# A change to a kernel

A Trainium2 kernel in raw Bass. Each change is traced through the code before it is run; then its result is given, and at the end why.

## The inputs

From the reference program:

~~~python
kernel_name = 'mk_adaln_d1_jaxref_r4_8ba7d6'
~~~

The reference program's inputs, by name, type and shape:

~~~text
L0_attn_x: float32 [1, 4096, 256]
L0_attn_Wq: float32 [256, 256]
L0_attn_Wk: float32 [256, 256]
L0_attn_Wv: float32 [256, 256]
L0_attn_Wo: float32 [256, 256]
L0_ffn_ln_scale: float32 [256]
L0_ffn_ln_bias: float32 [256]
L0_ffn_attn_w: float32 [256, 256]
L0_ffn_attn_b: float32 [256]
L0_ffn_gate_w: float32 [8, 256]
L0_ffn_w1: float32 [8, 256, 1024]
L0_ffn_b1: float32 [8, 1024]
L0_ffn_w2: float32 [8, 1024, 256]
L0_ffn_b2: float32 [8, 256]
L0_ffn_next_w: float32 [256, 256]
L0_ffn_next_b: float32 [256]
L0_c: float32 [1, 256]
L0_wmod: float32 [256, 1536]
~~~

## The kernel

This version passes the check below. Parts that the changes do not touch are left out, as marked.

~~~python
from contextlib import ExitStack
import numpy as np
import concourse.bass as bass
from concourse import mybir
from concourse.alu_op_type import AluOpType as ALU
F32 = mybir.dt.float32
BF16 = mybir.dt.bfloat16
F32R = mybir.dt.float32r
ACT = mybir.ActivationFunctionType
AX_X = mybir.AxisListType.X
P = 128
S = 4096
D = 256
HEADS = 16
HD = D // HEADS
QUADS = 4
JH = HEADS // QUADS
CW = 512
CHUNKS = S // CW
TILES = CW // P
HALF = D // P
PARTS = 2
Q_PART = (0, 1, 0)
# ... lines 24 to 26 left out
KROWS = len(Q_PART) * HD
RT = 64
RTILES = P // RT
# ... lines 30 to 35 stand in the diff
SPREADS = 16 * RTILES * TILES
VW = HD + 1
EXPERTS = 8
HID = 1024
HK = HID // P
K_HALVES = (slice(0, HK // 2), slice(HK // 2, HK))
NEG = -3.0e38
EPS = 1e-5
FREE = 1
TASKS = [(g, c) for g in range(QUADS) for c in range(CHUNKS)]
# ... lines 46 to 48 left out
LAST_OF_QUAD = [LAST[CHUNKS * (g + 1) - 1] for g in range(QUADS)]
UNITS = [(n, t, kc, b) for n, (g, c) in enumerate(TASKS) for kc in range(c + 1) for t in range(TILES)
         for b in range(JP)]
# ... lines 52 to 54 left out
KRING = 14
QRING = 6
PROBS = 4
# ... lines 58 to 70 left out
def plan():
    pe_order, act_order, dve_order, sp_order = [], [], [], []
    pe = act = dve = 0.0
    mode = "pair"
    free = {b: 0.0 for b in BANKS}
    reader = {b: None for b in BANKS}
    exp_end, pv_end, rows, main_end = {}, {}, {}, {}
# ... lines 78 to 133 left out
        after = read_by(banks) if banks else None
# ... lines 135 to 212 left out
def build(nc, x, wqk, wvT, woT, lnsb, attnT, attnb, w1, b1, w2, b2, nextT, nextb, cvec, wmod,
          rope, ident, halves, later, ownrows, out):
    parts = nc.dram_tensor("parts_scratch", [PARTS, 2, HD // 2, 2 * JH, QUADS, S], F32, kind="Internal").ap()
    with ExitStack() as whole:
        def sem(name):
            return whole.enter_context(nc.semaphore(name))
        def keep(name, shape, dt=F32):
            return whole.enter_context(nc.sbuf_tensor(name, shape, dt))
# ... lines 221 to 228 left out
        project(nc, sem, bank, whole, dict(
            x=x, wqk=wqk, wvT=wvT, woT=woT, cvec=cvec, wmod=wmod, rope=rope, ident=ident, parts=parts,
            id_f=id_f, mod_bc=mod_bc, mod_col=mod_col, wo_g=wo_g, att_o=att_o, halves=halves, later=later,
            ownrows=ownrows))
# ... lines 233 to 235 left out
def begin(engine, *semaphores):
    for s in semaphores:
        engine.sem_inc(s, FREE)
def alone(engine, passed):
    engine.sem_inc(passed, 1)
# ... lines 241 to 247 left out
def project_block(nc, sem, bank, ctx, a, v_all):
    def sb(name, shape, dt=F32):
        return ctx.enter_context(nc.sbuf_tensor(name, shape, dt))
# ... lines 251 to 263 left out
    xs = sb("xs", [P, 2, TILES, D])
    stats = sb("stats", [P, 2, TILES, 6])
# ... lines 266 to 271 stand in the diff
    qk = sb("qk", [P, 2, 2, CW])
    rot = sb("rot", [P, 2, 2, 2, CW])
    rest = sb("rest", [P, 2, 2, 2, CW])
    pp = [sb(f"p{n + 1}", [P, 2, 2, CW], F32R) for n in range(PARTS)]
    passed_dve, passed_pool, passed_sp = sem("passed_dve"), sem("passed_pool"), sem("passed_sp")
# ... lines 277 to 279 left out
    mod_ps, mod_ev, gate_st, wo_rdy, const_p = sem("mod_ps"), sem("mod_ev"), sem("gate_st"), sem("wo_rdy"), sem("const_p")
    x_in = [sem("x_in0"), sem("x_in1")]
# ... lines 282 to 287 stand in the diff
    cos_done, sin_done, rot_done = sem("cos_done"), sem("sin_done"), sem("rot_done")
    p1_done, p2_done = sem("p1_done"), sem("p2_done")
# ... lines 290 to 292 left out
    def slots(engine, slot):
# ... lines 294 to 297 left out
        for c in range(5, CHUNKS + 1):
            slot(0, c)
    with nc.Block() as block:
        @block.sync
        def _(sp):
            begin(sp, *stored)
            def load_x(i, off):
                if off >= 2:
                    sp.wait_ge(xn_done, TILES * (i * 2 + off - 1))
                    alone(sp, passed_sp)
                sp.dma_start(xs[:, off % 2, :, :],
# ... lines 309 to 317 left out
            def store(i, off, n):
                done = (p1_done, p2_done)[n]
                sp.wait_ge(done, (FREE if n == 1 else 0) + 2 * (i * 2 + off) + 2)
                alone(sp, passed_sp)
                for z in range(2):
                    rows = slice(z * P // 2, (z + 1) * P // 2)
                    for eo in range(2):
                        sp.dma_start(a["parts"][n, eo, :, :, 2 * z:2 * z + 2, bass.ds((i * 2 + off) * CW, CW)]
                                     .rearrange("d h b s -> (d h) b s"),
                                     pp[n][rows, eo, :, :].bitcast(F32)).then_inc(stored[n], 16)
# ... lines 328 to 339 left out
            def slot(i, off):
# ... lines 341 to 344 left out
                if off + 3 < CHUNKS:
# ... lines 346 to 350 left out
            for n in range(PARTS):
                sp.wait_ge(stored[n], FREE + 16 * STORES * CHUNKS)
        @block.gpsimd
        def _(pool):
# ... lines 355 to 357 left out
            def inverse_std(i, off):
                pool.wait_ge(mv_done, TILES * (i * 2 + off + 1))
                if off >= 2:
                    pool.wait_ge(xn_done, TILES * (i * 2 + off - 1))
# ... lines 362 to 370 stand in the diff
                if off:
                    pool.wait_ge(rot_done, 2 * (i * 2 + off - 1))
                for eo in range(2):
                    pool.wait_ge(qk_ev, 2 * (i * 2 + off) + eo + 1)
                    nc.gpsimd.tensor_tensor(rest[:, par, eo, :, :], qk[:, eo, :, :],
                                            cs[:, par, 1:2, :].broadcast_to([P, 2, CW]), ALU.mult)\
                        .then_inc(sin_done, 1)
            def slot(i, off):
                if off < CHUNKS:
                    by_sin(i, off)
                if off + 2 < CHUNKS:
# ... lines 382 to 387 left out
        def _(dve):
            begin(dve, p2_done)
            def moments(i, off):
                par = off % 2
                dve.wait_ge(x_in[par], 16 * (i + off // 2 + 1))
                for t in range(TILES):
# ... lines 394 to 409 stand in the diff
                if off:
                    dve.wait_ge(p2_done, FREE + 2 * (i * 2 + off - 1))
                for eo in range(2):
                    dve.wait_ge(qk_ev, 2 * (i * 2 + off) + eo + 1)
                    nc.vector.tensor_tensor(rot[:, par, eo, :, :], qk[:, eo, :, :],
                                            cs[:, par, 0:1, :].broadcast_to([P, 2, CW]), ALU.mult)\
                        .then_inc(cos_done, 1)
            def rotate(i, off):
                par = off % 2
                dve.wait_ge(sin_done, 2 * (i * 2 + off) + 2)
                dve.wait_ge(cos_done, 2 * (i * 2 + off) + 2)
                for eo in range(2):
                    nc.vector.tensor_tensor(rot[:, par, eo, :, :], rot[:, par, eo, :, :], rest[:, par, 1 - eo, :, :],
                                            ALU.subtract if eo == 0 else ALU.add).then_inc(rot_done, 1)
            def cut(i, off):
                par = off % 2
                dve.wait_ge(rot_done, 2 * (i * 2 + off) + 2)
                dve.wait_ge(stored[1], FREE + 16 * STORES * (i * 2 + off))
                for eo in range(2):
                    dve.wait_ge(p1_done, 2 * (i * 2 + off) + eo + 1)
                    nc.vector.tensor_tensor(pp[1][:, eo, :, :], rot[:, par, eo, :, :], pp[0][:, eo, :, :].bitcast(F32),
                                            ALU.subtract).then_inc(p2_done, 1)
            def modulation():
# ... lines 433 to 441 left out
                for n, k in enumerate((2, 5)):
                    gate = a["mod_bc"][:, k * D:(k + 1) * D]
                    nc.vector.tensor_scalar(gate_s[:, n, :], gate, 0.0, 2.0, ALU.is_ge, ALU.mult).then_inc(gate_st, 1)
                    nc.vector.scalar_tensor_tensor(out=gate_m[:, n, :], in0=gate, scalar=-1.0, in1=gate,
                                                   op0=ALU.mult, op1=ALU.max).then_inc(gate_st, 1)
# ... lines 447 to 450 left out
                for n, k in enumerate((2, 5)):
                    nc.vector.scalar_tensor_tensor(out=a["mod_bc"][:, k * D:(k + 1) * D], in0=gate_s[:, n, :],
                                                   scalar=-1.0, in1=gate_m[:, n, :], op0=ALU.add, op1=ALU.mult)\
                        .then_inc(gate_st, 1)
                dve.wait_ge(gate_st, 8)
                for h in range(HALF):
                    nc.vector.tensor_tensor(a["wo_g"][:, h, :], w_o[:, h, :], a["mod_bc"][:, 2 * D:3 * D], ALU.mult)\
# ... lines 458 to 461 left out
            dve.wait_ge(silu_s, 1)
            nc.vector.reciprocal(c_exp[:, :], c_inv[:, :]).then_inc(silu_s, 1)
# ... lines 464 to 470 stand in the diff
                                        None, ALU.add).then_inc(mod_ev, 1)
            dve.wait_ge(silu_s, 3)
            dve.wait_ge(ones_set, 1)
            for h in range(HALF):
                nc.vector.tensor_scalar(c_wide[:, h, :], ones[:, :], c_silu[:, h:h + 1], None, ALU.mult)\
                    .then_inc(silu_s, 1)
# ... lines 477 to 484 stand in the diff
                    moments(i, off + 2)
                if off:
# ... lines 487 to 490 left out
            modulation()
        @block.scalar
# ... lines 493 to 498 stand in the diff
                    act.wait_ge(v_ps, TILES * (i * 2 + off - 1))
                for h in range(HALF):
                    act.wait_ge(hT_ps, HALF * (i * 2 + off) + h + 1)
                    nc.scalar.activation(hT[:, off % 2, h, :], bank(T_BANKS[h]), ACT.Identity,
                                         bias=a["mod_col"][:, h:h + 1], scale=a["mod_col"][:, 2 + h:3 + h])\
# ... lines 504 to 512 left out
            def take_v(i, off):
                for t in range(TILES):
                    act.wait_ge(v_ps, TILES * (i * 2 + off) + t - t % 2 + 2)
                    nc.scalar.activation(
                        v_all[:, :, bass.ds((i * 2 + off) * TILES + t, 1), :, 0:HD]
                        .rearrange("p g o j d -> p g (o j) d"),
                        bank(V_BANKS[t // 2])[:, (t % 2) * D:(t % 2 + 1) * D]
                        .rearrange("p (g j d) -> p g j d", g=QUADS, j=JH), ACT.Copy).then_inc(v_ev, 1)
            def part1(i, off):
                act.wait_ge(stored[0], FREE + 16 * STORES * (i * 2 + off))
                act.wait_ge(p2_done, FREE + 2 * (i * 2 + off))
                for eo in range(2):
# ... lines 525 to 530 stand in the diff
                    take_qk(i, off)
                if off + 1 < CHUNKS:
                    modulate(i, off + 1)
                if off < CHUNKS:
# ... lines 535 to 538 left out
        def _(pe):
# ... lines 540 to 548 left out
            def turn(i, off):
                pe.wait_ge(xn_done, TILES * (i * 2 + off + 1))
                if off:
                    pe.wait_ge(hT_ev, HALF * (i * 2 + off))
                for h in range(HALF):
# ... lines 554 to 556 left out
                    mm.then_inc(hT_ps, 1)
# ... lines 558 to 591 left out
            pe.wait_ge(hT_ev, HALF * CHUNKS)
# ... lines 593 to 597 left out
            pe.wait_ge(qk_ev, 2 * CHUNKS)
            mod_columns(((2, 3), (3, 4)))
def attend_block(nc, sem, bank, ctx, a, v_all):
    def sb(name, shape, dt=F32):
        return ctx.enter_context(nc.sbuf_tensor(name, shape, dt))
    k_aug = sb("k_aug", [P, JP, KRING, CW], F32R)
    q_aug = sb("q_aug", [P, QRING, JP, CW], F32R)
    prob = sb("prob", [P, PROBS, JH, CW])
    o_sb = sb("o_sb", [P, 2, CW])
    id_h = sb("id_h", [P, RTILES, P], F32R)
    later_h = sb("later_h", [P, RTILES, P], F32R)
    mx = sb("mx", [P, QRING, RTILES, JP, TILES, CHUNKS])
    nm = sb("nm", [P, QRING, RTILES, JP, TILES])
# ... lines 611 to 618 stand in the diff
    score_done, most_done, turn_done, norm_done, pv_done = (sem("score_done"), sem("most_done"), sem("turn_done"),
                                                            sem("norm_done"), sem("pv_done"))
    act_read, dve_read = sem("act_read"), sem("dve_read")
    masks_cut = sem("masks_cut")
    nm_done, cut_done, linv_done = sem("nm_done"), sem("cut_done"), sem("linv_done")
# ... lines 624 to 630 stand in the diff
            def load_parts(to, heads, runs, g, c, done):
                rows = a["parts"][:, :, :, heads, g:g + 1, c * CW:(c + 1) * CW]\
                    .rearrange("n e d (b r) o s -> r (n e d) (b o) s", r=RTILES)
                for r in range(RTILES):
                    for block, part, blocks in runs:
                        first = r * RT + block * HD
                        sp.dma_start(to[first:first + blocks * HD].bitcast(F32), rows[r, part * HD:(part + blocks) * HD])\
                            .then_inc(done, 16)
            def load_keys(k):
# ... lines 640 to 645 stand in the diff
                load_parts(q_aug[:, n % QRING, :, :], slice(0, JH), Q_RUNS, *TASKS[n], q_in[n % QRING])
            def spread(n):
                sp.wait_ge(act_read, ACT_AT["turn", n, None])
                for r in range(RTILES):
                    rows = slice(r * RT + KROWS, r * RT + ROWS)
                    for t in range(TILES):
                        first = (t * RTILES + r) * MCOLS
                        sp.dma_start(q_aug[rows, n % QRING, :, t * P:(t + 1) * P].bitcast(F32),
# ... lines 654 to 669 stand in the diff
            for kind, n in SP_ORDER:
                if kind == "queries":
                    load_queries(n)
                elif kind == "keys":
                    load_keys(n)
# ... lines 675 to 681 stand in the diff
        @block.tensor
        def _(pe):
# ... lines 684 to 689 left out
            def scores(s, b, banks, after):
# ... lines 691 to 696 left out
                keys = k_aug[:, b, key_slot(n, kb // TILES)[0], kb % TILES * P:(kb % TILES + 1) * P]
                for r in range(RTILES):
                    rows = slice(r * RT, r * RT + ROWS)
                    mm = nc.tensor.matmul(bank(banks[r])[:, q0:CW], keys[rows], q_aug[rows, n % QRING, b, q0:CW],
# ... lines 701 to 711 left out
            def most(i, banks, after):
                n, t, kc, b = UNITS[i]
                width = unit_width(i)
                if t == 0 and b == 0:
                    slot, loaded = key_slot(n, kc)
                    pe.wait_ge(k_in[slot], loaded)
# ... lines 718 to 720 left out
                for r in range(RTILES):
                    rows = slice(r * RT, r * RT + KROWS)
# ... lines 723 to 746 left out
            def values(s):
# ... lines 748 to 753 left out
                for j in range(JH):
                    mm = nc.tensor.matmul(pv[32 * j:32 * j + VW, q0:CW], v_all[:, g, kb, j, :],
                                          prob[:, s % PROBS, j, q0:CW], start=(kb == 0), stop=(s == LAST[n]),
# ... lines 757 to 759 left out
            pe.wait_ge(pad_set, 1)
            pe.wait_ge(pv_zero, 1)
            for kind, i, b, banks, after in PE_ORDER:
# ... lines 763 to 770 stand in the diff
                elif kind == "turn":
                    turn(i, banks, after)
# ... lines 773 to 775 left out
        def _(act):
            def exponent(s, j, from_bank):
                q0 = CW - step_width(s)
# ... lines 779 to 781 left out
                nc.scalar.activation(prob[:, s % PROBS, j, q0:CW], bank(from_bank)[:, q0:CW], ACT.Exp,
                                     scale=float(HD) ** -0.5).then_inc(act_read, 1)
# ... lines 784 to 794 left out
            act.wait_ge(pv_zero, 1)
# ... lines 796 to 803 left out
        def _(dve):
            def most(i, r, from_bank):
                n, t, kc, b = UNITS[i]
                dve.wait_ge(most_done, RTILES * i + r + 1)
                nc.vector.tensor_reduce(mx[:, n % QRING, r, b, t, kc:kc + 1], bank(from_bank)[:, 0:unit_width(i)], AX_X,
                                        ALU.max).then_inc(dve_read, 1)
            def negate(n):
                c = TASKS[n][1]
                dve.wait_ge(dve_read, DVE_AT["most", LAST_UNIT[n], RTILES - 1])
# ... lines 813 to 815 left out
            def norm(n, from_bank):
# ... lines 817 to 821 left out
                nc.vector.tensor_tensor(
# ... lines 823 to 825 left out
                    ALU.mult).then_inc(dve_read, 1)
            nc.vector.memset(pv, 0.0).then_inc(pv_zero, 1)
# ... lines 828 to 835 left out
        def _(pool):
            nc.gpsimd.memset(nm_p[:, :, :].bitcast(F32), 0.0).then_inc(pad_set, 1)
            pool.wait_ge(pad_set, 1)
            pool.wait_ge(masks_in, 32)
# ... lines 840 to 843 left out
            def cut(n):
# ... lines 845 to 849 left out
                nc.gpsimd.tensor_tensor(lo, nm[:, n % QRING, :, :, :], hi.bitcast(F32), ALU.subtract).then_inc(cut_done, 1)
            for n in range(len(TASKS)):
                cut(n)
def feed(nc, sem, bank, a):
    with ExitStack() as ctx:
        x1 = ctx.enter_context(nc.sbuf_tensor("x1", [P, S // P, D], F32))
        xaT = a["att_o"][:, :, :].rearrange("p (c h t) d -> p c h (t d)", c=CHUNKS, h=HALF)
        def weights(name, shape, dt=F32):
            return ctx.enter_context(nc.sbuf_tensor(name, shape, dt))
# ... lines 859 to 863 left out
        with ExitStack() as mine:
            mix_block(nc, sem, bank, mine, a, x1, xaT, e)
        with ExitStack() as mine:
            expert_block(nc, sem, bank, mine, a, x1, xaT, e)
def mix_block(nc, sem, bank, ctx, a, x1, xaT, e):
    def sb(name, shape, dt=F32):
        return ctx.enter_context(nc.sbuf_tensor(name, shape, dt))
# ... lines 871 to 874 left out
    xs = sb("xs2", [P, 2, TILES, D])
    oc = sb("oc", [P, 2, TILES, D])
    oT = sb("oT", [P, 2, HALF, CW])
    stats = sb("stats2", [P, 2, 2, TILES, 6])
# ... lines 879 to 884 stand in the diff
    x3T = sb("x3T", [P, HALF, CW])
    passed_dve, passed_pool, passed_sp = sem("m_passed_dve"), sem("m_passed_pool"), sem("m_passed_sp")
    w_in, x_in, o_in = sem("m_w_in"), [sem("m_x_in0"), sem("m_x_in1")], [sem("m_o_in0"), sem("m_o_in1")]
    half_set = sem("m_half_set")
# ... lines 889 to 894 stand in the diff
    O_BANKS, H_BANKS, X3_BANKS, WO_BANKS = (0, 1), (2, 3), (4, 5), (6, 7)
    SLOTS = CHUNKS + 2
    def there(i, off):
        return not isinstance(i, int) or 0 <= off < CHUNKS
# ... lines 899 to 906 left out
    with nc.Block() as block:
        @block.sync
        def _(sp):
            def load_o(i, off):
                if off >= 2:
                    sp.wait_ge(oT_ps, HALF * (i * 2 + off - 1))
                    alone(sp, passed_sp)
                sp.dma_start(oc[:, off % 2, :, :], a["att_o"][:, bass.ds((i * 2 + off) * TILES, TILES), :])\
                    .then_inc(o_in[off % 2], 16)
            def load_x(i, off):
                if off >= 2:
                    sp.wait_ge(x1_done, FREE + 2 * (i * 2 + off - 1))
# ... lines 919 to 935 left out
            for par in range(2):
                sp.wait_ge(o_in[par], 16 * CHUNKS // 2)
                sp.wait_ge(x_in[par], 16 * CHUNKS // 2)
        @block.tensor
        def _(pe):
# ... lines 941 to 947 left out
            def turn_o(i, off):
# ... lines 949 to 951 left out
                if off >= 3:
                    pe.wait_ge(xa_done, FREE + HALF * (i * 2 + off - 3))
                turn(i, off, O_BANKS, oc[:, off % 2], oT_ps)
            def slot(i, off):
                if there(i, off):
                    pe.wait_ge(oT_ev, HALF * (i * 2 + off + 1))
                    pe.wait_ge(x1_done, FREE + 2 * (i * 2 + off))
# ... lines 959 to 966 left out
                if there(*back):
                    pe.wait_ge(xn_done[1], FREE + TILES * (i * 2 + off - 1))
                    pe.wait_ge(x3T_ev, FREE + HALF * (i * 2 + off - 2))
                    turn(*back, X3_BANKS, xn[:, 1, off % 2], x3_ps)
                if there(i, off + 1):
                    turn_o(i, off + 1)
                if there(i, off - 1):
# ... lines 974 to 976 left out
                    turn(i, off - 1, H_BANKS, h2[:, (off - 1) % 2], h2_ps)
                if there(*back):
                    pe.wait_ge(w_in, 48)
                    pe.wait_ge(x3T_ev, FREE + HALF * (i * 2 + off - 1))
                    if there(i, off + 1):
                        pe.wait_ge(oT_ev, HALF * (i * 2 + off + 2))
                    for m in range(HALF):
                        if not there(i, off + 1):
                            pe.wait_ge(xa_done, FREE + HALF * (off - 3) + m + 1)
# ... lines 986 to 988 left out
                        mm.then_inc(at_ps, 1)
            turn_o(0, 0)
# ... lines 991 to 997 stand in the diff
                for h in range(HALF):
                    act.wait_ge(oT_ps, HALF * (i * 2 + off) + h + 1)
                    nc.scalar.activation(oT[:, off % 2, h, :], bank(O_BANKS[h]), ACT.Copy).then_inc(oT_ev, 1)
            def slot(i, off):
                if there(i, off - 2):
                    act.wait_ge(at_ps, FREE + HALF * (i * 2 + off - 2))
                    for h in range(HALF):
                        act.wait_ge(x3_ps, FREE + HALF * (i * 2 + off - 2) + h + 1)
                        nc.scalar.activation(x3T[:, h, :], bank(X3_BANKS[h]), ACT.Identity,
                                             bias=ln_col[:, HALF + h:HALF + h + 1], scale=ln_col[:, h:h + 1])\
                            .then_inc(x3T_ev, 1)
                if there(i, off + 1):
                    take_o(i, off + 1)
                if there(i, off - 1):
                    if off >= 2:
                        act.wait_ge(xa_done, FREE + HALF * (i * 2 + off - 2))
                    for h in range(HALF):
# ... lines 1015 to 1020 stand in the diff
                        nc.scalar.activation(e["w1_p"][0][:, h, :], e["w1_s"][:, h, :], ACT.Copy).then_inc(e["w1_hi"], 1)
                if off == SLOTS - 3:
# ... lines 1023 to 1025 left out
                            .then_inc(e["w2_hi"], 1)
            take_o(0, 0)
            act.wait_ge(w_in, 48)
# ... lines 1029 to 1035 stand in the diff
                for t in range(TILES):
# ... lines 1037 to 1050 stand in the diff
                    dve.wait_ge(x_in[par], 16 * (i + off // 2 + 1))
                    for b in range(2):
                        dve.wait_ge(wo_ps, 2 * (i * 2 + off) + b + 1)
                        nc.vector.tensor_tensor(
                            x1[:, bass.ds((i * 2 + off) * TILES + 2 * b, 2), :],
                            bank(WO_BANKS[b]).rearrange("p (t d) -> p t d", t=2),
                            xs[:, par, 2 * b:2 * b + 2, :], ALU.add).then_inc(x1_done, 1)
                    dve.wait_ge(x1_done, FREE + 2 * (i * 2 + off) + 2)
                    alone(dve, passed_dve)
                    tile = lambda t: x1[:, bass.ds((i * 2 + off) * TILES + t, 1), :].rearrange("p o d -> p (o d)")
                    moments(0, i, off, tile)
# ... lines 1062 to 1075 stand in the diff
                        dve.wait_ge(at_ps, FREE + HALF * (i * 2 + off - 2) + m + 1)
                        nc.vector.scalar_tensor_tensor(
                            out=xaT[:, bass.ds(i * 2 + off - 2, 1), m, :].rearrange("p o s -> p (o s)"), in0=bank(O_BANKS[m]),
                            scalar=ab_col[:, m:m + 1], in1=h2T[:, par, m, :], op0=ALU.add, op1=ALU.add)\
                            .then_inc(xa_done, 1)
            slots(dve, slot)
        @block.gpsimd
        def _(pool):
            nc.gpsimd.memset(half_neg[:, :], -0.5).then_inc(half_set, 1)
            pool.wait_ge(half_set, 1)
            def inverse_std(k, i, off):
                par = off % 2
                pool.wait_ge(mv_done[k], TILES * (i * 2 + off + 1))
                if off >= 2 or (k == 1 and off >= 1):
                    pool.wait_ge(xn_done[k], (FREE if k else 0) + TILES * (i * 2 + off - 1))
# ... lines 1091 to 1099 stand in the diff
                    inverse_std(0, i, off)
                if there(i, off - 1):
                    inverse_std(1, i, off - 1)
                if there(i, off):
                    pool.wait_ge(xn_done[0], TILES * (i * 2 + off + 1))
                    if off >= 2:
                        pool.wait_ge(h2_ps, HALF * (i * 2 + off - 1))
                        pool.wait_ge(xn_done[1], FREE + TILES * (i * 2 + off - 1))
                    nc.gpsimd.tensor_tensor(
                        h2[:, par, :, :], xn[:, 0, par, :, :],
                        a["mod_bc"][:, 4 * D:5 * D].unsqueeze(1).broadcast_to([P, TILES, D]), ALU.mult).then_inc(scaled, 1)
                    pool.wait_ge(scaled, i * 2 + off + 1)
                    nc.gpsimd.tensor_tensor(
                        h2[:, par, :, :], h2[:, par, :, :],
                        a["mod_bc"][:, 3 * D:4 * D].unsqueeze(1).broadcast_to([P, TILES, D]), ALU.add).then_inc(h2_done, 1)
            slots(pool, slot)
            for h in range(HALF):
                pool.wait_ge(e["w1_hi"], h + 1)
                nc.gpsimd.tensor_tensor(e["w1_p"][1][:, h, :], e["w1_s"][:, h, :], e["w1_p"][0][:, h, :].bitcast(F32),
                                        ALU.subtract).then_inc(e["w1_lo"], 1)
            for n, ks in enumerate(K_HALVES):
                pool.wait_ge(e["w2_hi"], n + 1)
                nc.gpsimd.tensor_tensor(e["w2_p"][1][:, ks, :], e["w2_s"][:, ks, :], e["w2_p"][0][:, ks, :].bitcast(F32),
                                        ALU.subtract).then_inc(e["w2_lo"], 1)
def expert_block(nc, sem, bank, ctx, a, x1, xaT, early):
    def sb(name, shape, dt=F32):
        return ctx.enter_context(nc.sbuf_tensor(name, shape, dt))
# ... lines 1127 to 1143 left out
    passed_sp, passed_pool, passed_dve = sem("e_passed_sp"), sem("e_passed_pool"), sem("e_passed_dve")
# ... lines 1145 to 1164 left out
    with nc.Block() as block:
        @block.sync
        def _(sp):
# ... lines 1168 to 1192 left out
            def slot(i, off):
# ... lines 1194 to 1196 left out
                if off:
                    e = i * 2 + off - 1
                    for b in range(MB):
                        sp.wait_ge(y_done, FREE + 2 * e + b + 1)
# ... lines 1201 to 1206 left out
            sp.dma_start(nb_bc[:, :], a["nextb"].rearrange("(a n) -> a n", a=1).broadcast_to([P, D])).then_inc(w_in, 16)
            slots(sp, slot)
            for b in range(MB):
                sp.wait_ge(y_out[b], FREE + 16 * EXPERTS)
        @block.tensor
        def _(pe):
            def slot(i, off):
# ... lines 1214 to 1225 left out
                if off:
# ... lines 1227 to 1229 left out
                    pe.wait_ge(y_pre, FREE + 2 * (e - 1))
# ... lines 1231 to 1250 left out
        def _(act):
            def high(to, src, done):
                nc.scalar.activation(to, src, ACT.Copy).then_inc(done, 1)
# ... lines 1254 to 1263 left out
            def slot(i, off):
                e = i * 2 + off
                if off < EXPERTS:
# ... lines 1267 to 1269 left out
                    for k in range(HK + 1):
                        if k < HK:
# ... lines 1272 to 1274 left out
                            nc.scalar.activation(hid[:, k % HB, :], bank(k % HB), ACT.Gelu,
                                                 bias=b1_s[:, off % 2, k:k + 1]).then_inc(h_act, 1)
# ... lines 1277 to 1281 left out
                if off:
                    for b in range(MB):
                        act.wait_ge(y_pre, FREE + 2 * (e - 1) + b + 1)
                        act.wait_ge(y_done, FREE + 2 * (e - 1))
# ... lines 1286 to 1288 left out
        def _(dve):
            def cut_x(i, off):
# ... lines 1291 to 1299 left out
                nc.vector.tensor_tensor(lo, tokens, hi.bitcast(F32), ALU.subtract).then_inc(x_lo, 1)
            def slot(i, off):
                e = i * 2 + off
                if off < EXPERTS:
                    if off:
                        dve.wait_ge(e_ps, HALF * e)
                    for k in range(HK):
                        dve.wait_ge(h_hi, e * HK + k + 1)
                        nc.vector.tensor_tensor(hid_p[1][:, k, :], hid[:, k % HB, :], hid_p[0][:, k, :].bitcast(F32),
                                                ALU.subtract).then_inc(h_lo, 1)
                if off < EXPERTS - 1:
                    cut_x(i, off + 1)
                if off:
                    for b in range(MB):
                        dve.wait_ge(n_ps, 2 * (e - 1) + b + 1)
                        dve.wait_ge(y_out[b], FREE + 16 * (e - 1))
# ... lines 1316 to 1318 left out
                    for b in range(MB):
                        dve.wait_ge(y_act, 2 * (e - 1) + b + 1)
                        nc.vector.tensor_tensor(yg[:, b, :, :], yg[:, b, :, :],
                                                a["mod_bc"][:, 5 * D:6 * D].unsqueeze(1).broadcast_to([P, 2, D]),
                                                ALU.mult).then_inc(y_gate, 1)
                    for b in range(MB):
                        dve.wait_ge(y_gate, 2 * (e - 1) + b + 1)
                        nc.vector.tensor_tensor(y[:, b, :, :], yg[:, b, :, :],
                                                x1[:, bass.ds((e - 1) * 2 + 16 * b, 2), :], ALU.add).then_inc(y_done, 1)
                if off < EXPERTS:
                    dve.wait_ge(b2_in[off % 2], 16 * (i + off // 2 + 1))
                    for m in range(HALF):
# ... lines 1331 to 1336 left out
                        nc.vector.tensor_tensor(eo_p[1][:, m, :], eoT[:, m, :], eo_p[0][:, m, :].bitcast(F32),
                                                ALU.subtract).then_inc(e_lo, 1)
# ... lines 1339 to 1346 left out
        def _(pool):
            def slot(i, off):
                e = i * 2 + off
                if 0 < off < EXPERTS:
                    pool.wait_ge(e_ps, HALF * e)
                    for half, ks in enumerate(K_HALVES):
                        pool.wait_ge(w2_hi, 2 * e + half + 1)
                        nc.gpsimd.tensor_tensor(w2_p[1][:, ks, :], w2_s[:, ks, :], w2_p[0][:, ks, :].bitcast(F32),
                                                ALU.subtract).then_inc(w2_lo, 1)
                if off < EXPERTS - 1:
                    pool.wait_ge(h_ps, HK * (e + 1))
                    for h in range(HALF):
                        pool.wait_ge(w1_hi, 2 * (e + 1) + h + 1)
                        nc.gpsimd.tensor_tensor(w1_p[1][:, h, :], w1_s[:, h, :], w1_p[0][:, h, :].bitcast(F32),
                                                ALU.subtract).then_inc(w1_lo, 1)
# ... lines 1362 to 1413 left out
~~~

## The check

Each version is built for the chip and then run in the instruction-level simulator with its race detector on. The run must end, and the outputs must be finite and agree with the reference within bounds. A version can fail by a data race, a semaphore race, a deadlock, NaN or inf, wrong values, a read of memory that it has not written, or a refusal by the build. The simulator fills memory that was never written with NaN and refuses most reads of bytes that still belong to an earlier tile.

## Change 1, to the kernel above

~~~diff
--- before.py
+++ after.py
@@ -30,6 +30,7 @@
 JP = JH // RTILES
 Q_LOADS = 16 * RTILES * len(Q_RUNS)
 K_LOADS = 16 * RTILES * len(K_RUNS)
+ONES_LOADS = 16 * RTILES
 MCOLS = PARTS * JP
 ROWS = KROWS + MCOLS
 NMROWS = TILES * RTILES * MCOLS
@@ -266,6 +267,8 @@
     mv = sb("mv", [P, 2, TILES, 2])
     var_e = sb("var_e", [P, 2, TILES])
     rstd = sb("rstd", [P, 2, TILES])
+    mean_n = sb("mean_n", [P, 2, TILES])
+    shift = sb("shift", [P, 2, TILES])
     xn = sb("xn", [P, TILES, D])
     hT = sb("hT", [P, 2, HALF, CW])
     cs = sb("cs", [P, 2, 2, CW])
@@ -282,6 +285,7 @@
     cs_in = [sem("cs_in0"), sem("cs_in1")]
     st_done, mv_done, var_done, rstd_done, xn_done = (sem("st_done"), sem("mv_done"), sem("var_done"),
                                                       sem("rstd_done"), sem("xn_done"))
+    mean_done, shift_done = sem("mean_done"), sem("shift_done")
     hT_ps, hT_ev = sem("hT_ps"), sem("hT_ev")
     qk_ps, qk_ev = sem("qk_ps"), sem("qk_ev")
     v_ps, v_ev = sem("v_ps"), sem("v_ev")
@@ -362,9 +366,16 @@
                 alone(pool, passed_pool)
                 nc.gpsimd.tensor_scalar(var_e[:, off % 2, :], mv[:, off % 2, :, 1], EPS, None, ALU.add)\
                     .then_inc(var_done, 1)
+                nc.gpsimd.tensor_scalar(mean_n[:, off % 2, :], mv[:, off % 2, :, 0], -1.0, None, ALU.mult)\
+                    .then_inc(mean_done, 1)
                 pool.wait_ge(var_done, i * 2 + off + 1)
                 nc.gpsimd.tensor_tensor(rstd[:, off % 2, :], var_e[:, off % 2, :], half_neg[:, :], ALU.pow)\
                     .then_inc(rstd_done, 1)
+                pool.wait_ge(mean_done, i * 2 + off + 1)
+                pool.wait_ge(rstd_done, i * 2 + off + 1)
+                alone(pool, passed_pool)
+                nc.gpsimd.tensor_tensor(shift[:, off % 2, :], mean_n[:, off % 2, :], rstd[:, off % 2, :], ALU.mult)\
+                    .then_inc(shift_done, 1)
             def by_sin(i, off):
                 par = off % 2
                 pool.wait_ge(cs_in[par], 16 * (i + off // 2 + 1))
@@ -394,16 +405,10 @@
                     nc.vector.bn_stats(stats[:, par, t, :], xs[:, par, t, :]).then_inc(st_done, 1)
                 for t in range(TILES):
                     dve.wait_ge(st_done, TILES * (i * 2 + off) + t + 1)
+                    if off >= 2 and t == 0:
+                        dve.wait_ge(shift_done, i * 2 + off - 1)
                     alone(dve, passed_dve)
                     nc.vector.bn_aggr(mv[:, par, t, :], stats[:, par, t, :]).then_inc(mv_done, 1)
-            def normalise(i, off):
-                par = off % 2
-                dve.wait_ge(rstd_done, i * 2 + off + 1)
-                if off:
-                    dve.wait_ge(hT_ps, HALF * (i * 2 + off))
-                for t in range(TILES):
-                    nc.vector.tensor_scalar(xn[:, t, :], xs[:, par, t, :], mv[:, par, t, 0:1],
-                                            rstd[:, par, t:t + 1], ALU.subtract, ALU.mult).then_inc(xn_done, 1)
             def by_cos(i, off):
                 par = off % 2
                 dve.wait_ge(cs_in[par], 16 * (i + off // 2 + 1))
@@ -464,7 +469,6 @@
             dve.wait_ge(silu_s, 2)
             nc.vector.tensor_tensor(c_silu[:, :], c_col[:, :], c_exp[:, :], ALU.mult).then_inc(silu_s, 1)
             moments(0, 0)
-            normalise(0, 0)
             dve.wait_ge(mod_ps, 1)
             for k, plus in ((0, 0.0), (1, 1.0)):
                 nc.vector.tensor_scalar(a["mod_col"][:, 2 * k:2 * k + 2], bank(QK_BANKS)[:, 2 * k:2 * k + 2], plus,
@@ -477,8 +481,6 @@
             def slot(i, off):
                 if off:
                     rotate(i, off - 1)
-                if off + 1 < CHUNKS:
-                    normalise(i, off + 1)
                 if off < CHUNKS:
                     by_cos(i, off)
                 if off + 2 < CHUNKS:
@@ -493,6 +495,15 @@
         def _(act):
             act.wait_ge(c_in, 16)
             nc.scalar.activation(c_exp[:, :], c_col[:, :], ACT.Exp, scale=-1.0).then_inc(silu_e, 1)
+            def normalise(i, off):
+                par = off % 2
+                act.wait_ge(shift_done, i * 2 + off + 1)
+                if off:
+                    act.wait_ge(hT_ps, HALF * (i * 2 + off))
+                for t in range(TILES):
+                    nc.scalar.activation(xn[:, t, :], xs[:, par, t, :], ACT.Identity, bias=shift[:, par, t:t + 1],
+                                         scale=rstd[:, par, t:t + 1]).then_inc(xn_done, 1)
+            normalise(0, 0)
             act.wait_ge(mod_ev, 2)
             def modulate(i, off):
                 if off >= 2:
@@ -525,6 +536,8 @@
                     act.wait_ge(rot_done, 2 * (i * 2 + off) + eo + 1)
                     nc.scalar.activation(pp[0][:, eo, :, :], rot[:, off % 2, eo, :, :], ACT.Copy).then_inc(p1_done, 1)
             def slot(i, off):
+                if off + 1 < CHUNKS:
+                    normalise(i, off + 1)
                 if off:
                     part1(i, off - 1)
                 if off < CHUNKS:
@@ -611,8 +624,7 @@
     nm_p = sb("nm_p", [P, QRING, P], F32R)
     l_inv = sb("l_inv", [P, 2, TILES, JH, 1])
     m_rows = sb("m_rows", [NMROWS, 2, P])
-    masks_in, ones_in, ones_put, pad_set, pv_zero = (sem("masks_in"), sem("ones_in"), sem("ones_put"),
-                                                     sem("pad_set"), sem("pv_zero"))
+    masks_in, ones_in, pad_set, pv_zero = sem("masks_in"), sem("ones_in"), sem("pad_set"), sem("pv_zero")
     k_in = [sem(f"k_in{r}") for r in range(KRING)]
     q_in = [sem(f"q_in{r}") for r in range(QRING)]
     rows_in = [sem(f"rows_in{r}") for r in range(QRING)]
@@ -624,7 +636,7 @@
     pv = bank(PV_BANK)
     def key_slot(n, kc):
         k = TASKS[n][0] * CHUNKS + kc
-        return k % KRING, K_LOADS * (k // KRING + 1)
+        return k % KRING, ONES_LOADS + K_LOADS * (k // KRING + 1)
     with nc.Block() as block:
         @block.sync
         def _(sp):
@@ -640,6 +652,10 @@
                 if k >= KRING:
                     sp.wait_ge(score_done, JH * (LAST_OF_QUAD[(k - KRING) // CHUNKS] + 1))
                 load_parts(k_aug[:, :, k % KRING, :], slice(JH, 2 * JH), K_RUNS, k // CHUNKS, k % CHUNKS, k_in[k % KRING])
+                if k < KRING:
+                    for r in range(RTILES):
+                        rows = slice(r * RT + KROWS, r * RT + ROWS)
+                        sp.dma_start(k_aug[rows, :, k, :].bitcast(F32), prob[0:MCOLS, 0, 0:JP, :]).then_inc(k_in[k], 16)
             def load_queries(n):
                 if n >= QRING:
                     sp.wait_ge(score_done, JH * (LAST[n - QRING] + 1))
@@ -654,16 +670,11 @@
                                      m_rows[first:first + MCOLS, n % 2, :].unsqueeze(1)
                                      .broadcast_to([MCOLS, JP, P])).then_inc(rows_in[n % QRING], 16)
             sp.dma_start(prob[0:MCOLS, 0, 0:JP, :], a["ownrows"]).then_inc(ones_in, 16)
+            load_queries(0)
+            sp.wait_ge(ones_in, 16)
             load_keys(0)
-            load_queries(0)
             sp.dma_start(o_sb[:, 0, 0:RTILES * P], a["halves"].rearrange("p h c -> p (h c)")).then_inc(masks_in, 16)
             sp.dma_start(o_sb[:, 1, 0:RTILES * P], a["later"].rearrange("p h c -> p (h c)")).then_inc(masks_in, 16)
-            sp.wait_ge(ones_in, 16)
-            for r in range(RTILES):
-                rows = slice(r * RT + KROWS, r * RT + ROWS)
-                for b in range(JP):
-                    sp.dma_start(k_aug[rows, b, :, :].bitcast(F32), prob[0:MCOLS, 0, b:b + 1, :]
-                                 .broadcast_to([MCOLS, KRING, CW])).then_inc(ones_put, 16)
             for n in range(1, FETCH):
                 load_keys(n)
                 load_queries(n)
@@ -675,7 +686,7 @@
                 else:
                     spread(n)
             for r in range(KRING):
-                sp.wait_ge(k_in[r], K_LOADS * len(range(r, QUADS * CHUNKS, KRING)))
+                sp.wait_ge(k_in[r], ONES_LOADS + K_LOADS * len(range(r, QUADS * CHUNKS, KRING)))
             for r in range(QRING):
                 sp.wait_ge(q_in[r], Q_LOADS * len(range(r, len(TASKS), QRING)))
                 sp.wait_ge(rows_in[r], SPREADS * len(range(r, len(TASKS), QRING)))
@@ -763,8 +774,6 @@
                 if kind == "most":
                     most(i, banks, after)
                 elif kind == "score":
-                    if i == 0 and b == 0:
-                        pe.wait_ge(ones_put, 16 * RTILES * JP)
                     scores(i, b, banks, after)
                 elif kind == "values":
                     values(i)
@@ -879,6 +888,8 @@
     mv = sb("mv2", [P, 2, 2, TILES, 2])
     var_e = sb("var_e2", [P, 2, 2, TILES])
     rstd = sb("rstd2", [P, 2, 2, TILES])
+    mean_n = sb("mean_n2", [P, 2, 2, TILES])
+    shift = sb("shift2", [P, 2, 2, TILES])
     xn = sb("xn2", [P, 2, 2, TILES, D])
     h2 = sb("h2", [P, 2, TILES, D])
     h2T = sb("h2T", [P, 2, HALF, CW])
@@ -889,6 +900,7 @@
     oT_ps, oT_ev, wo_ps, x1_done = sem("oT_ps"), sem("oT_ev"), sem("wo_ps"), sem("x1_done")
     st_done, mv_done, var_done, rstd_done, xn_done = (
         [sem(f"m_{name}{k}") for k in range(2)] for name in ("st_done", "mv_done", "var_done", "rstd_done", "xn_done"))
+    mean_done, shift_done = ([sem(f"m_{name}{k}") for k in range(2)] for name in ("mean_done", "shift_done"))
     scaled, h2_done = sem("m_scaled"), sem("h2_done")
     h2_ps, x3_ps, h2T_ev, x3T_ev, at_ps, xa_done = (sem("h2_ps"), sem("x3_ps"), sem("h2T_ev"), sem("x3T_ev"),
                                                     sem("at_ps"), sem("xa_done"))
@@ -991,7 +1003,13 @@
             slots(pe, slot)
         @block.scalar
         def _(act):
-            begin(act, x3T_ev)
+            begin(act, x3T_ev, xn_done[1])
+            def normalise(k, i, off, src):
+                par = off % 2
+                act.wait_ge(shift_done[k], i * 2 + off + 1)
+                for t in range(TILES):
+                    nc.scalar.activation(xn[:, k, par, t, :], src(t), ACT.Identity, bias=shift[:, k, par, t:t + 1],
+                                         scale=rstd[:, k, par, t:t + 1]).then_inc(xn_done[k], 1)
             def take_o(i, off):
                 if off >= 2:
                     act.wait_ge(wo_ps, 2 * (i * 2 + off - 1))
@@ -1015,6 +1033,15 @@
                         act.wait_ge(h2_ps, HALF * (i * 2 + off - 1) + h + 1)
                         nc.scalar.activation(h2T[:, (off - 1) % 2, h, :], bank(H_BANKS[h]), ACT.Copy)\
                             .then_inc(h2T_ev, 1)
+                if there(i, off):
+                    if off >= 2:
+                        act.wait_ge(scaled, i * 2 + off - 1)
+                    normalise(0, i, off, lambda t: x1[:, bass.ds((i * 2 + off) * TILES + t, 1), :]
+                              .rearrange("p o d -> p (o d)"))
+                if there(i, off - 1):
+                    if off >= 2:
+                        act.wait_ge(x3_ps, FREE + HALF * (i * 2 + off - 2))
+                    normalise(1, i, off - 1, lambda t: h2[:, (off - 1) % 2, t, :])
                 if off == SLOTS - 4:
                     act.wait_ge(e["w1_in"], 16)
                     for h in range(HALF):
@@ -1029,7 +1056,7 @@
             slots(act, slot)
         @block.vector
         def _(dve):
-            begin(dve, x1_done, xa_done, xn_done[1])
+            begin(dve, x1_done, xa_done)
             dve.wait_ge(w_in, 48)
             def moments(k, i, off, src):
                 par = off % 2
@@ -1037,14 +1064,10 @@
                     nc.vector.bn_stats(stats[:, k, par, t, :], src(t)).then_inc(st_done[k], 1)
                 for t in range(TILES):
                     dve.wait_ge(st_done[k], TILES * (i * 2 + off) + t + 1)
+                    if t == 0 and off >= 2:
+                        dve.wait_ge(shift_done[k], i * 2 + off - 1)
                     alone(dve, passed_dve)
                     nc.vector.bn_aggr(mv[:, k, par, t, :], stats[:, k, par, t, :]).then_inc(mv_done[k], 1)
-            def normalise(k, i, off, src):
-                par = off % 2
-                dve.wait_ge(rstd_done[k], i * 2 + off + 1)
-                for t in range(TILES):
-                    nc.vector.tensor_scalar(xn[:, k, par, t, :], src(t), mv[:, k, par, t, 0:1],
-                                            rstd[:, k, par, t:t + 1], ALU.subtract, ALU.mult).then_inc(xn_done[k], 1)
             def slot(i, off):
                 par, last = off % 2, (off - 1) % 2
                 if there(i, off):
@@ -1062,14 +1085,6 @@
                 if there(i, off - 1):
                     dve.wait_ge(h2_done, i * 2 + off)
                     moments(1, i, off - 1, lambda t: h2[:, last, t, :])
-                if there(i, off):
-                    if off >= 2:
-                        dve.wait_ge(scaled, i * 2 + off - 1)
-                    normalise(0, i, off, tile)
-                if there(i, off - 1):
-                    if off >= 2:
-                        dve.wait_ge(x3_ps, FREE + HALF * (i * 2 + off - 2))
-                    normalise(1, i, off - 1, lambda t: h2[:, last, t, :])
                 if there(i, off - 2):
                     dve.wait_ge(h2T_ev, HALF * (i * 2 + off - 1))
                     for m in range(HALF):
@@ -1091,9 +1106,16 @@
                 alone(pool, passed_pool)
                 nc.gpsimd.tensor_scalar(var_e[:, k, par, :], mv[:, k, par, :, 1], EPS, None, ALU.add)\
                     .then_inc(var_done[k], 1)
+                nc.gpsimd.tensor_scalar(mean_n[:, k, par, :], mv[:, k, par, :, 0], -1.0, None, ALU.mult)\
+                    .then_inc(mean_done[k], 1)
                 pool.wait_ge(var_done[k], i * 2 + off + 1)
                 nc.gpsimd.tensor_tensor(rstd[:, k, par, :], var_e[:, k, par, :], half_neg[:, :], ALU.pow)\
                     .then_inc(rstd_done[k], 1)
+                pool.wait_ge(mean_done[k], i * 2 + off + 1)
+                pool.wait_ge(rstd_done[k], i * 2 + off + 1)
+                alone(pool, passed_pool)
+                nc.gpsimd.tensor_tensor(shift[:, k, par, :], mean_n[:, k, par, :], rstd[:, k, par, :], ALU.mult)\
+                    .then_inc(shift_done[k], 1)
             def slot(i, off):
                 par = off % 2
                 if there(i, off):
~~~

### Trace

1. The hunks in order.
- Constants: `ONES_LOADS = 16 * RTILES`, which is 32 since RTILES = 128/64 = 2.
- Projection buffers `mean_n`, `shift`, `[P, 2, TILES]` each, 32 bytes per partition each.
- Semaphores `mean_done`, `shift_done`.
- Pool `inverse_std`: a negated mean, then `shift = mean_n * rstd`.
- DVE `moments`: a wait on `shift_done` before `bn_aggr`. DVE `normalise` and its calls are removed.
- ACT: `normalise` added as an activation with `scale=rstd`, `bias=shift`, called first for (0,0), then in each slot.
- Attention: `ones_put` removed, `key_slot` target raised by 32, `load_keys` copies `prob[0:MCOLS, 0, 0:JP, :]` into `k_aug[rows, :, k, :]` for k < KRING. The start of the SP stream is reordered, the final waits are raised, and the PE wait on `ones_put` is removed.
- Mix block: the same move of `normalise` to ACT, with `mean_n2`, `shift2`, semaphore pairs, and `begin` for `xn_done[1]` moved from DVE to ACT.

2. Arithmetic of the move. The old form is (x - mean) * rstd. The new form is rstd * x + (-mean * rstd). The Trainium skill's ScalarE page gives `func(scale * in + bias)` with `[128,1]` pointer operands allowed, so `rstd[:, par, t:t + 1]` and `shift[:, par, t:t + 1]` are legal. `mean_n` is written by Pool in the same call, before `pool.wait_ge(mean_done, i*2+off+1)`. Pool then also waits for `rstd_done` before the product. The producers of both operands are therefore complete, and the values agree up to rounding.

3. Projection buffer reuse. Does `bn_aggr` for chunk 2 overwrite `mv` parity 0 while Pool still reads chunk 0? At off = 2 DVE waits `shift_done >= 1`. Shift 0 follows waits on `mean_done` and `rstd_done`, and the latter follows `var_done`, so both reads of `mv` have ended. At off = 7 the target is 6, which is chunk 5, the same parity. `rstd` and `shift` parity 0 are rewritten by Pool at off = 2 only after `xn_done >= 4*(2-1) = 4`, which is ACT's last read for chunk 0. `xs` is reloaded under `sp.wait_ge(xn_done, TILES * (i*2+off-1))`, which now counts the ACT reads. `xn` is single-buffered. ACT waits `hT_ps >= HALF*off` before rewriting it. These close.

4. Is there a cycle in the projection? ACT's `normalise(0,0)` waits `shift_done >= 1`, which needs `mv_done >= 4` from DVE's `moments(0,0)`. DVE reaches that after `silu_s` 2, and the ACT half of that chain, `silu_e`, was issued before `normalise(0, 0)`. In slot 3, ACT needs shift 4 (target 5), produced by Pool in slot 2 after `by_sin(2)`. That needs `qk_ev` of chunk 2, produced by ACT in its slot 2. DVE supplies moments 4 in its slot 2, waiting only for `shift_done >= 3`. At slot 7 no `normalise` runs. The printed lines show no cycle. The prologue calls for chunk 1 are in left-out lines.

5. Mix block. `normalise(0, i, off)` on ACT follows `shift_done[0] >= off+1`. Pool makes this from moments of `x1` in DVE slot off, after PE's `wo_ps`. `normalise(1, off-1)` reads `h2`, complete because DVE's moments waited for `h2_done`. Could Pool overwrite `h2` early? It waits `xn_done[1] >= FREE + TILES*(off-1)`, now met by ACT reads. At slot 2, ACT first waits for `x3_ps` of chunk 0, and PE's turn there needs `xn_done[1] >= 5`, which ACT supplied in slot 1. ACT's wait for `h2_ps` of chunk 1 needs `h2_done` 2, which follows ACT's own slot 1 `normalise(0)`. `begin(act, x3T_ev, xn_done[1])` keeps FREE added exactly once. No cycle or lost count appears.

6. Key semaphore counts. For k < 14 slot k receives K_LOADS plus RTILES DMAs of 16, which is ONES_LOADS + K_LOADS. The target at `k // KRING` = 0 equals this. For k = 14, slot 0, the target is ONES_LOADS + 2*K_LOADS and only `load_parts` adds. With 32 keys in all, the final wait agrees too. Waiting for the full total covers every DMA outstanding on the slot. The destination rows KROWS to ROWS are disjoint from the part rows, because ROWS = KROWS + MCOLS. The counting closes.

7. Source of the ones. Who owns `prob[0:MCOLS, 0, 0:JP, :]` while it is read? It is filled by `sp.dma_start(prob[0:MCOLS, 0, 0:JP, :], a["ownrows"])`, and `sp.wait_ge(ones_in, 16)` precedes `load_keys(0)`. The first read is therefore of landed data. JP = 4/2 = 2, so the region is heads 0 and 1 of prob slot 0. ACT writes the same region: `nc.scalar.activation(prob[:, s % PROBS, j, q0:CW], ...)`, for s = 0, 4, 8 and so on, with j = 0 and 1, on all partitions.
Before the change, every copy of the ones was issued at the start, and PE waited for `ones_put` before score 0. The exponent of step 0 could not run until all copies had completed.

8. What orders the new reads against exponent 0? For key 0, `most` of unit 0 waits `k_in[0]` with the ones included, before the first score. That read closes. Key 1 is copied in its own `load_keys(1)`, counted only on `k_in[1]`. Task 0 is (g=0, c=0) and its scores use only key 0. PE may wait for `k_in[1]` early if maxima of task 1 are planned ahead, and the plan is left out. That cannot cover all fourteen. Keys 8 to 13 belong to quad 1, tasks 8 to 13, and QRING = 6 query slots mean `load_queries(8)` itself waits for the scores through `LAST[2]`. No maximum of task 8 can therefore precede score 0, so `k_in[8]` is not awaited before exponent 0.

9. Could the copies instead be ordered after all ACT writes? `load_keys(k)` for k < 14 has no wait of its own, because the `score_done` wait is under `k >= KRING`. If key 8 is issued late, after some spread, it may follow some exponents. ACT still rewrites prob slot 0 at every fourth step. Nothing in `exponent`'s printed form names `k_in`, and PE waits on it only at the maxima that first need that key. The DMA read is then open against the next write of slot 0. A few waits between exponents (lines 779 to 781) are left out, but the removed `ones_put` was a wait protecting this read, and `k_in` is not consumed there in any printed line. A SP DMA also does not complete at issue.

10. Value consequence. A copy that is late reads exponentials where ownrows values belong. The rows of `k_aug` that carry the subtraction of the maximum would then be wrong. Even a serendipitous schedule gives wrong scores, though that shows only at the end.

11. Weighing. The `normalise` moves hold in both blocks and the new counts agree. The fault is the SP DMA read of `prob[0:MCOLS, 0, 0:JP, :]` for later keys against ACT's exponent writes to the same bytes, with the `ones_put` guard removed. A race detector meets this during attention, before any output is compared. The forecast is a data race, with wrong values as the lesser alternative.

Verdict before the run: it fails with a data race (chance of passing: 4 in 100).

### Result

The version failed with a data race.

~~~text
RaceCondition: Single-core race (core 0)
WRITE(prob) without proper synchronization with prior op READ(prob) that updates k_in3 to 96, but this WRITE only waited on k_in3 >= 0. The prior op is SDMA packets on HWDGE queue of SP (qSPDynamicHW) engines 0,1,2,3 (#133 on engine 0).
Prior Instruction I-1385 :  SP DMACopy out=[dt.float32@k_aug_set+1607168:[[14336, 4], [7168, 2], [1, 512]]] in=[dt.float32@prob_set:[[8192, 4], [512, 2], [1, 512]]] queue=qSPDynamicHW mode=Copy oob_is_err=True cce_op=AluOpType.bypass single_packet=False ant_dge_precooked=False  update:S[k_in3]+=16
Current Instruction I-16318 : ACT Activation wait:S[score_done]>=1 out=[dt.float32@prob_set:[[8192, 128], [1, 512]]] in=[dt.float32@banks_set+1024:[[4096, 128], [1, 512]], 0, 0.25, 0] func=ActivationFunctionType.Exp  update:S[act_read]++1
~~~

## Trying a fix

Steps 7 to 9 found this fault: the message's READ(prob) is the r = 1 copy for key 3, raising `k_in3` to 96, and its WRITE is an exponent waiting only on `score_done`. Reading `a["ownrows"]` directly supplies an unchanging source, keeps per-slot counting and needs no SBUF.

~~~diff
--- before.py
+++ after.py
@@ -656,5 +656,5 @@
                     for r in range(RTILES):
                         rows = slice(r * RT + KROWS, r * RT + ROWS)
-                        sp.dma_start(k_aug[rows, :, k, :].bitcast(F32), prob[0:MCOLS, 0, 0:JP, :]).then_inc(k_in[k], 16)
+                        sp.dma_start(k_aug[rows, :, k, :].bitcast(F32), a["ownrows"]).then_inc(k_in[k], 16)
             def load_queries(n):
                 if n >= QRING:
~~~

Every ones copy now reads the input that filled `prob`, with the same shape and dtype, so no exponent can alter its source. Counts stay at `ONES_LOADS + K_LOADS`. The first fill of `prob` remains; `ones_in`, `k_in[0]` and `score_done` order it before the first exponent. The patch brings no space or count risk. The main risk is a fault hidden later, chiefly in the mix block's moved `normalise`, whose printed waits recount cleanly. Chance of passing: 88 in 100.

The patched version was refused by the build.

~~~text
DOES NOT COMPILE: [INTERNAL_ERROR] [NCC_INLA001] Unhandled exception with message: === BIR verification failed ===
Reason: Instruction output is consumed by FP32r matmult I-1990 but is not rounded to FP32r
Instruction: I-1347
Opcode: DMACopy
Instruction Source: (DMACopy: I-1347)Source Kernel "kernel:"File "kernel.py",line 658
Output index: 0
Argument AP:
Access Pattern: [[14336,4],[7168,2],[1,512]]
Offset: 688128
Memory Location: {k_aug}@SB<0,92864>(128x57344)#Internal DebugInfo: <k_aug||[128, 2, 14, 512]>
[cut]
~~~

### A second try, on top of the first

The first try had the cause of the race right, but its patch fell short, because the build refused the new source before any run could judge the race. Refused output I-1347 lies at offset 688128, which is 48 times 14336: partition `KROWS`, key slot 0, the r = 0 ones copy. An FP32r matmul reads it, and the first try fed it straight from external `a["ownrows"]`. The unchanged baseline feeds those rows from F32 SBUF tensor `prob`, itself filled by DMA from `ownrows`, and builds. A repair therefore has to keep an SBUF source of that form, yet one that no exponent writes. A separate `own_rows` of `[MCOLS, JP, CW]` supplies both. The one `prob` fill moves there, and `ones_in` still covers its landing before `load_keys(0)`.

~~~diff
--- before.py
+++ after.py
@@ -625,4 +625,5 @@
     l_inv = sb("l_inv", [P, 2, TILES, JH, 1])
     m_rows = sb("m_rows", [NMROWS, 2, P])
+    own_rows = sb("own_rows", [MCOLS, JP, CW])
     masks_in, ones_in, pad_set, pv_zero = sem("masks_in"), sem("ones_in"), sem("pad_set"), sem("pv_zero")
     k_in = [sem(f"k_in{r}") for r in range(KRING)]
@@ -656,5 +657,5 @@
                     for r in range(RTILES):
                         rows = slice(r * RT + KROWS, r * RT + ROWS)
-                        sp.dma_start(k_aug[rows, :, k, :].bitcast(F32), a["ownrows"]).then_inc(k_in[k], 16)
+                        sp.dma_start(k_aug[rows, :, k, :].bitcast(F32), own_rows[:, :, :]).then_inc(k_in[k], 16)
             def load_queries(n):
                 if n >= QRING:
@@ -670,5 +671,5 @@
                                      m_rows[first:first + MCOLS, n % 2, :].unsqueeze(1)
                                      .broadcast_to([MCOLS, JP, P])).then_inc(rows_in[n % QRING], 16)
-            sp.dma_start(prob[0:MCOLS, 0, 0:JP, :], a["ownrows"]).then_inc(ones_in, 16)
+            sp.dma_start(own_rows[:, :, :], a["ownrows"]).then_inc(ones_in, 16)
             load_queries(0)
             sp.wait_ge(ones_in, 16)
~~~

`own_rows` is written once, before every copy, and never again, so the race is gone; the copies regain an SBUF source like the accepted one. Counts are unchanged. The buffer takes 4096 bytes per partition. With `k_aug` at 92864, the printed attention buffers end near 221376 of 229376, so it should fit. Remaining risks are the verifier treating this buffer unlike `prob`, and a later fault in the mix block. Chance of passing: 85 in 100.

The patched version passed the check.

The race and the build refusal are both gone, in the simulator; the patched version was not run on a chip. The patch cures: it adds no wait, and its price is 4096 bytes per partition. "has to keep an SBUF source of that form" is too strong: `load_parts` fills other `k_aug` rows from internal DRAM scratch `parts`. The forecast's 221376 leaves out `own_rows`: with it the printed buffers end at 225472. Comparing it with 229376 also guessed where reserved scratch lies. No run tested the `normalise` or count hunks alone.

## Why change 1 failed

The rule comes from the race message and from the Trainium skill's DMA page: only the full completion increment shows that a DMA's data has landed. Without that wait, or another order after the read, nothing keeps a compute engine from overwriting the DMA's source too early.

Before the change, PE waited `ones_put` for 16 * 2 * 2 = 64 before score 0. `score_done` thus told ACT that all four broadcast copies had ended.

The first try met a second rule, which comes from the build: an output that an FP32r matmul reads must count as rounded to FP32r. The DMA straight from the external input `ownrows` did not. The same rows copied from an F32 SBUF tensor were accepted, from `prob` before and from `own_rows` now.

A chip can be harmed too: a late copy would put exponentials into `k_aug`'s extra rows, and copies for keys loaded later would likely read an already overwritten source (not run).

The trace in hindsight. The forecast was right. Steps 7 to 9 decided it. Step 8 argued from keys 8 to 13; the reported pair is key 3, already in quad 0.

Step 5, "ACT first waits for `x3_ps`": the code first waits `at_ps` for FREE + 0 = 1. Step 10, "Even a serendipitous schedule gives wrong scores": a copy that finishes before the write has the right ones. Step 4, "waiting only for `shift_done >= 3`": `moments` also waits for `x_in` and `st_done`, and the load behind `x_in` waits for `xn_done` >= 4 * 3 = 12, which ACT reaches in its slot 1, so no cycle follows. Step 9, "only at the maxima that first need that key": `most` waits for `k_in` at `t == 0 and b == 0` for every task and key chunk, which still does not cover key 3 before exponent 0.

Steps 4, 8 and 9 lean on left-out lines. The result settles the doubt about unseen waits before exponent 0 for `k_in3`. The patched version supports the `normalise` moves and the counts in the simulator.

To carry over. When a copy out of a borrowed buffer is split up and given new semaphores, check that the buffer's next writer is still ordered after the reads of every one of those copies. For a compute engine such as ACT and these SP copies, that means a wait, directly or through another engine, from which the full completion of each follows.
